# A change to a kernel

A Trainium2 kernel in raw Bass. Each change is traced through the code before it is run; then its result is given, and at the end why.

## The inputs

The reference program's inputs, by name, type and shape:

~~~text
L0_attn_hidden_states: float32 [1, 1024, 512]
L0_attn_qkv_w: float32 [12288, 512]
L0_attn_out_w: float32 [512, 4096]
L0_attn_gate_w: float32 [4096, 512]
L0_attn_norm_w: float32 [4096]
L0_ffn_gate_w: float32 [8, 512]
L0_ffn_lora_A: float32 [8, 64, 512]
L0_ffn_lora_B: float32 [8, 512, 64]
L1_attn_Wq: float32 [512, 4096]
L1_attn_bq: float32 [4096]
L1_attn_Wk: float32 [512, 4096]
L1_attn_bk: float32 [4096]
L1_attn_Wv: float32 [512, 4096]
L1_attn_bv: float32 [4096]
L1_attn_Wo: float32 [4096, 512]
L1_attn_bo: float32 [512]
L1_attn_gq: float32 [128]
L1_attn_gk: float32 [128]
L1_ffn_gate_w: int32 [512, 1792]
L1_ffn_gate_z: int32 [4, 1792]
L1_ffn_gate_s: float32 [4, 1792]
L1_ffn_up_w: int32 [512, 1792]
L1_ffn_up_z: int32 [4, 1792]
L1_ffn_up_s: float32 [4, 1792]
L1_ffn_down_w: int32 [1792, 512]
L1_ffn_down_z: int32 [14, 512]
L1_ffn_down_s: float32 [14, 512]
~~~

## The kernel

This version passes the check below. Parts that the changes do not touch are left out, as marked.

~~~python
from contextlib import ExitStack
import numpy as np
import concourse.bass as bass
from concourse import mybir
F32 = mybir.dt.float32
F32R = mybir.dt.float32r
I32 = mybir.dt.int32
U32 = mybir.dt.uint32
ACT = mybir.ActivationFunctionType
ALU = mybir.AluOpType
AX_X = mybir.AxisListType.X
ds = bass.ds
P = 128
TOK = 1024
NT = TOK // P
D = 512
KB = D // P
HALF = 512
HEADS = 32
HD = 128
LN_EPS = 1e-5
CHUNK = P
CH = HALF // CHUNK
# ... lines 24 to 34 left out
def wait(eng, sem, value):
    if isinstance(value, int) and value <= 0:
        return
    eng.wait_ge(sem, value)
# ... lines 39 to 44 left out
class Shared:
    def __init__(self, nc, ctx):
        def sb(name, shape, dt=F32):
            return ctx.enter_context(nc.sbuf_tensor(name, shape, dt))
# ... lines 49 to 57 left out
        self.rstd = sb("ln_rstd", [P, NT])
        self.power = sb("power", [P, NT])
class LayerNorm:
    def __init__(self, nc, ctx, name, sh):
        def sem(s):
            return ctx.enter_context(nc.semaphore(f"{name}_{s}"))
        self.sh = sh
# ... lines 65 to 74 left out
    def link(self, dve, ins):
        self.chained += 1
        ins.then_inc(self.chain, 1)
        dve.wait_ge(self.chain, self.chained)
    def tile_stats(self, dve, t):
        sh = self.sh
        self.chained += 1
        dve.bn_stats(sh.stats[:, t, :], sh.x_nat[:, t, :]).then_inc(self.chain, 1)
        self.stats_at[t] = self.chained
    def half_stats(self, dve, j):
        for t in range(j * CH, (j + 1) * CH):
            if t in self.input_at:
                dve.wait_ge(self.chain, self.input_at[t])
            self.tile_stats(dve, t)
        for t in range(j * CH, (j + 1) * CH):
            self.aggregate(dve, t)
    def vector_stats(self, dve, t):
        self.tile_stats(dve, t)
        if t:
            self.aggregate(dve, t - 1)
        if t == NT - 1:
            self.aggregate(dve, t)
            for u in range(CH):
                self.vector_norm(dve, u)
    def aggregate(self, dve, t):
        sh = self.sh
        dve.wait_ge(self.chain, self.stats_at[t])
        ins = dve.bn_aggr(sh.mv[:, t, :], sh.stats[:, t, :])
        self.chained += 1
        ins.then_inc(self.chain, 1)
        if (t + 1) % CH == 0:
            dve.wait_ge(self.chain, self.chained)
            half = slice(t + 1 - CH, t + 1)
            dve.tensor_scalar(sh.var[:, half], sh.mv[:, half, 1], LN_EPS, None, ALU.add).then_inc(self.var_ready, 1)
    def pool_root(self, pool, halves=(0, 1)):
        sh = self.sh
        for j in halves:
            half = slice(j * CH, (j + 1) * CH)
            pool.wait_ge(self.var_ready, j + 1)
            pool.tensor_tensor(sh.rstd[:, half], sh.var[:, half], sh.power[:, half], ALU.pow).then_inc(self.root, 1)
    def vector_norm(self, dve, t):
        sh = self.sh
        dve.wait_ge(self.root, t // CH + 1)
        dve.tensor_scalar(sh.x_nat[:, t, :], sh.x_nat[:, t, :], sh.mv[:, t, 0:1], sh.rstd[:, t:t + 1],
                          ALU.subtract, ALU.mult).then_inc(self.normed, 1)
    def tensor_transpose(self, pe, banks, t):
        sh = self.sh
# ... lines 122 to 132 left out
    def vector_low(self, dve, banks, t):
        cut = slice(t * P, (t + 1) * P)
        dve.wait_ge(self.tr, t + 1)
        dve.wait_ge(self.hi, t + 1)
        dve.tensor_tensor(self.sh.xT_lo[:, :, cut], banks[t % len(banks)].rearrange("p (k n) -> p k n", k=KB),
                          f(self.sh.xT_hi[:, :, cut]), ALU.subtract).then_inc(self.lo, 1)
    def vector(self, dve, banks, start=0, end=NT + 1, lowered=0):
        for t in range(start, end):
            if CH <= t < NT:
                self.vector_norm(dve, t)
            if t > lowered:
                self.vector_low(dve, banks, t - 1)
def l0_attention(nc, sh, ln, ew, aw, x, xT, w, ow, norm_w, decay_in, expert_weights):
# ... lines 146 to 169 left out
    with ExitStack() as ctx:
        def sb(name, shape, dt=F32):
            return ctx.enter_context(nc.sbuf_tensor(f"a_{name}", shape, dt))
        def bank(name, shape):
            return ctx.enter_context(nc.psum_tensor(f"a_{name}", shape, F32))
        def sem(name):
            return ctx.enter_context(nc.semaphore(f"a_{name}"))
# ... lines 177 to 212 left out
        sq_sum = sb("sq_sum", [P, TOK])
# ... lines 214 to 248 left out
        y_done, y_added = sem("y_done"), sem("y_added")
# ... lines 250 to 257 left out
        xT_raw = [gated, squares, sq_sum, q_dec]
# ... lines 259 to 265 left out
        def last_two(h):
            return isinstance(h, int) and h >= HEADS - 2
        def made(g, pair, p):
            first = isinstance(g, int) and g == 0 and pair == KV
# ... lines 270 to 340 left out
        def _(pool):
# ... lines 342 to 346 left out
            pool.memset(sh.power[:, :], -0.5).then_inc(zeroed, 1)
            def raw(pair, row, cut):
                return w_raw[PARTS[pair][row]][:, cut, :]
            def weight_sums(g, pair):
# ... lines 351 to 354 left out
                pool.tensor_tensor(to[S1], raw(pair, 1, LOWER), raw(pair, 1, UPPER), ALU.add).then_inc(w_summed, 1)
# ... lines 356 to 387 left out
            pool.memset(sq_sum[:, :], 0.0).then_inc(zeroed, 1)
            pool.wait_ge(zeroed, 6)
            def half_out(h, b, j):
                cut = slice(j * HALF, (j + 1) * HALF)
                if isinstance(h, int) and h == HEADS - 1:
# ... lines 393 to 398 left out
                if not (isinstance(h, int) and h == HEADS - 1):
                    add_squares(h, j)
            def add_squares(h, j):
# ... lines 402 to 404 left out
                pool.tensor_tensor(sq_sum[:, cut], sq_sum[:, cut], squares[:, cut], ALU.add).then_inc(sq_added, 1)
            def step(h, b, attention, project, output, split):
# ... lines 407 to 423 left out
                if isinstance(h, int) and h == HEADS - 2:
# ... lines 425 to 433 left out
            pool.tensor_tensor(rms[:, :], ms[:, :], sh.power[:, :], ALU.pow).then_inc(rms_ready, 1)
            pool.wait_ge(const_in, 32)
            pool.wait_ge(half_added, CH)
            for t in range(CH, NT):
                pool.wait_ge(normalised, t - CH + 1)
                pool.tensor_tensor(sh.x_nat[:, t, :], sh.x_nat[:, t, :], acc[:, t, :], ALU.add).then_inc(added, 1)
            ln.pool_root(pool, (0,))
        @block.scalar
        def _(act):
# ... lines 443 to 445 left out
            def weight_high(g, pair, n):
                act.wait_ge(w_in[pair], 32 * (g + 1))
                wait(act, proj, NP * (g - 1) + len(ORDER) * (pair + 1))
                if n == L_A1:
                    t = PARTS[pair][0]
                    hi, from_ = w_hi[t][:, :, :], w_raw[t][:, :, :]
                elif n == L_A22:
                    t = PARTS[pair][1]
                    hi, from_ = w_hi[t][:, UPPER, :], w_raw[t][:, UPPER, :]
                else:
                    cut = {L_S12: slice(0, 4), L_S3: in_s[S3], L_S4: in_s[S4]}[n]
                    hi, from_ = s_hi[pair][:, cut, :], s_raw[pair][:, cut, :]
                    act.wait_ge(w_summed, 8 * g + 4 * pair + {L_S12: S2, L_S3: S3, L_S4: S4}[n])
                act.activation(hi, from_, ACT.Copy).then_inc(w_hi_done, 1)
# ... lines 460 to 468 left out
            weight_high(0, KV, L_A1)
            tokens_high(*X_PARTS[:KB])
            weight_high(0, KV, L_S12)
            weight_high(0, KV, L_A22)
            tokens_high(*X_PARTS[KB:])
            weight_high(0, KV, L_S3)
            weight_high(0, KV, L_S4)
# ... lines 476 to 510 left out
            def sigmoids(g, bg, s):
# ... lines 512 to 514 left out
                if s % 4 == 0 and not (isinstance(g, int) and g == 0 and pair == KV):
# ... lines 516 to 534 left out
            def step(h, b, attention, project, output, split):
                for s in range(NG):
# ... lines 537 to 547 left out
                    for at, pair, g in ((s, QG, h + 1), (s - 4, KV, h + 2)):
                        if (project, split)[pair == KV] and 0 <= at < 3:
                            for n in STAGES[at]:
                                weight_high(g, pair, n)
# ... lines 552 to 556 left out
                if isinstance(h, int) and h == HEADS - 2:
# ... lines 558 to 565 left out
            act.wait_ge(y_added, NT * (HEADS - 1))
# ... lines 567 to 569 left out
        def _(pe):
            def product(g, pair, p):
# ... lines 572 to 603 left out
                if isinstance(g, int) and g == 0 and pair == KV:
# ... lines 605 to 641 left out
            def output_tile(h, b, t):
                pe.wait_ge(ga_lo_done, 2 * h + t // CH + 1)
                pe.wait_ge(ow_lo_done, h + 1)
                wait(pe, y_added, NT * h + (t - 3 if t and last_two(h) else t))
                if isinstance(h, int) and h == HEADS - 2 and t == 1:
# ... lines 647 to 652 left out
            def step(h, b, attention, project, output, split):
                for s in range(NG):
                    if attention:
                        if isinstance(h, int) and h == 0 and s == 0:
# ... lines 657 to 663 left out
                    if project:
                        for p in (FIRST_PRODUCTS if isinstance(h, int) and h == -1 and s < 4 else PRODUCTS)[s % 4]:
# ... lines 666 to 668 left out
                    if isinstance(h, int) and h == HEADS and s == CH - 1:
                        mean_squares()
            def mean_squares():
                pe.wait_ge(sq_added, 2 * HEADS)
                for t in range(NT):
                    last = pe.matmul(s_ps[:, t:t + 1], sq_sum[:, t * P:(t + 1) * P], ones[:, :], start=True,
# ... lines 675 to 678 left out
        def _(dve):
# ... lines 680 to 712 left out
            def decay_q(h, b):
# ... lines 714 to 716 left out
                dve.tensor_tensor(q_dec[:, :].rearrange("p (c n) -> p c n", n=CHUNK),
                                  q_T[b][:, :].rearrange("p (c n) -> p c n", n=CHUNK),
                                  q_decay[b].broadcast_to([P, NT, CHUNK]), ALU.mult).then_inc(q_decayed, 1)
            def blocks(g, bg, kind):
                dve.wait_ge(silu, 6 * g + K1_S)
                wait(dve, kv_moved, MOVED * g)
                dve.transpose(kv_blocks[:, :, kind, :, :].rearrange("p r t y -> p t r y"),
                              (k_T[bg], v_T)[kind][:, :].rearrange("p (t r x) -> p t r x", r=GROUPS, x=BLK)).then_inc(
                    kv_blocked, 1)
            def mask_scores(h, b, j):
                dve.wait_ge(scored, 2 * h + j + 1)
                wait(dve, attn, 2 * (h - 1) + j + 1)
                dve.tensor_tensor(s_masked[:, j * HALF:(j + 1) * HALF].rearrange("p (c n) -> p c n", n=CHUNK),
                                  s_ps[:, :].rearrange("p (c n) -> p c n", n=CHUNK),
                                  mask[b].broadcast_to([P, CH, CHUNK]), ALU.mult).then_inc(masked, 1)
            def states(h, b, j):
                dve.wait_ge(upd, 2 * h + j + 1)
                wait(dve, attn, 2 * h)
                for c in range(j * CH, min((j + 1) * CH, NT - 1)):
# ... lines 736 to 738 left out
                    else:
                        dve.wait_ge(state_done, 7 * h + c)
                        ins = dve.scalar_tensor_tensor(out=state[:, c + 1, :], in0=state[:, c, :],
                                                       scalar=chunk_decay[b], in1=u,
                                                       op0=ALU.mult, op1=ALU.add)
                    ins.then_inc(state_done, 1)
            def gate_out(h, b, j):
# ... lines 746 to 749 left out
                dve.scalar_tensor_tensor(out=gated[:, cut], in0=o_ps[:, :], scalar=norm_sb[:, ds(h, 1)],
                                         in1=gate_T[b][:, cut], op0=ALU.mult, op1=ALU.mult).then_inc(gated_done, 1)
            def combine(g, bg, pair, n):
# ... lines 753 to 766 left out
                dve.tensor_tensor(to, onto, c_ps[n in (C22, C12)][:, :], ALU.add).then_inc(combined, 1)
            def activate(g, bg, n):
# ... lines 769 to 773 left out
                dve.tensor_tensor(to, to if from_ is None else from_, sig_tmp[(n - 1) % 2][:, :],
                                  ALU.mult).then_inc(silu, 1)
# ... lines 776 to 791 left out
            def add_output(h, t):
                dve.wait_ge(y_done, NT * h + t + 1)
                wait(dve, y_added, NT * (h - 1) + t + 1)
                dve.tensor_tensor(acc[:, t, :], acc[:, t, :], y_bank(h, t)[:, :], ALU.add).then_inc(y_added, 1)
            def step(h, b, attention, project, output, split):
                for s in range(NG):
# ... lines 798 to 811 left out
                    if output and not (isinstance(h, int) and h == HEADS and s >= CH):
                        add_output(h - 1, s)
                    if isinstance(h, int) and h == HEADS and s == CH - 1:
                        dve.wait_ge(ms_done, 1)
                        dve.tensor_scalar(ms[:, :], s_ps[:, 0:NT], 1.0 / (HEADS * HD), L0_EPS, ALU.mult,
                                          ALU.add).then_inc(ms_ready, 1)
# ... lines 818 to 820 left out
            dve.wait_ge(y_added, NT * (HEADS - 1) + CH)
            for t in range(CH):
                dve.scalar_tensor_tensor(out=sh.x_nat[:, t, :], in0=acc[:, t, :], scalar=rms[:, t:t + 1],
                                         in1=sh.x_nat[:, t, :], op0=ALU.mult, op1=ALU.add).then_inc(half_added, 1)
            dve.wait_ge(half_added, CH)
            ln.half_stats(dve, 0)
            for t in range(CH, NT):
                dve.wait_ge(added, t - CH + 1)
                dve.wait_ge(y_done, NT * (HEADS - 1) + t + 1)
                ln.chained += 1
                dve.scalar_tensor_tensor(out=sh.x_nat[:, t, :], in0=y_bank(HEADS - 1, t)[:, :], scalar=rms[:, t:t + 1],
                                         in1=sh.x_nat[:, t, :], op0=ALU.mult, op1=ALU.add).then_inc(ln.chain, 1)
                ln.input_at[t] = ln.chained
# ... lines 834 to 836 left out
class ExpertWeights:
    def __init__(self, nc, ctx):
        def sb(name, n, dt=F32R):
            return ctx.enter_context(nc.sbuf_tensor(f"e_{name}", [P, KB, n], dt))
        def sem(name):
            return ctx.enter_context(nc.semaphore(f"e_{name}"))
# ... lines 843 to 860 left out
def l0_experts(nc, sh, ln_in, ln, ew, lora_b, aw, next_weights):
    with ExitStack() as ctx:
        def sb(name, shape, dt=F32):
            return ctx.enter_context(nc.sbuf_tensor(f"e_{name}", shape, dt))
        def bank(name):
            return ctx.enter_context(nc.psum_tensor(f"e_{name}", [P, HALF], F32))
        def sem(name):
            return ctx.enter_context(nc.semaphore(f"e_{name}"))
# ... lines 869 to 891 left out
        ln_banks = [t[:, :] for t in t_ps]
# ... lines 893 to 897 left out
        y_ready, y_added = sem("y_ready"), sem("y_added")
# ... lines 899 to 906 left out
        def _(pool):
            pool.iota(order_i[:, :], pattern=[[-1, EXPERTS]], base=EXPERTS,
                      channel_multiplier=0).then_inc(order_ready, 1)
            ln_in.pool_root(pool, (1,))
            ew.split_low(pool, 2)
            for kind in range(3):
                aw.split_low(pool, 0, 0, kind)
            ln.pool_root(pool)
        @block.scalar
        def _(act):
# ... lines 917 to 919 left out
            for do, t in ORDER:
                if do == "x":
                    ln_in.scalar_high(act, ln_banks, t)
# ... lines 923 to 933 left out
            for kind in range(3):
                aw.split_high(act, 0, 0, kind)
# ... lines 936 to 942 left out
        def _(pe):
# ... lines 944 to 950 left out
            def route(j):
                pe.wait_ge(ln_in.lo, CH * (j + 1))
# ... lines 953 to 957 left out
            def down(t):
                pe.wait_ge(ln_in.lo, t + 1)
# ... lines 960 to 962 left out
            for do, t in ORDER:
                if do == "x":
                    ln_in.tensor_transpose(pe, ln_banks, t)
# ... lines 966 to 974 left out
            for i in range(NT + 1):
# ... lines 976 to 983 left out
                if i >= 1:
# ... lines 985 to 987 left out
                    if t >= 2:
                        pe.wait_ge(y_added, t - 1)
# ... lines 990 to 992 left out
        def _(dve):
            link = ln.link
            wide = [P, NT, EXPERTS]
            for t in range(CH):
                ln_in.vector_norm(dve, t)
            for t in range(CH):
                ln_in.vector_low(dve, ln_banks, t)
            ln_in.half_stats(dve, 1)
            ln_in.vector(dve, ln_banks, CH, CH + 1, CH)
            ln_in.vector(dve, ln_banks, CH + 1)
            dve.wait_ge(order_ready, 1)
            link(dve, dve.tensor_copy(order[:, 0, :], order_i[:, :]))
            dve.wait_ge(logits_ready, 1)
            lg_t = lg[:, 0:NT * EXPERTS].rearrange("p (t e) -> p t e", e=EXPERTS)
            link(dve, dve.tensor_reduce(total[:, :, :], lg_t, AX_X, ALU.max))
# ... lines 1008 to 1010 left out
            link(dve, dve.tensor_reduce(total[:, :, :], prob[:, :, :], AX_X, ALU.add))
            link(dve, dve.reciprocal(total[:, :, :], total[:, :, :]))
            link(dve, dve.tensor_tensor(prob[:, :, :], prob[:, :, :], total[:, :, :].broadcast_to(wide), ALU.mult))
            for n in range(2):
                link(dve, dve.tensor_reduce(top[n][:, :, :], prob[:, :, :], AX_X, ALU.max))
                link(dve, dve.tensor_tensor(place[:, :, :], prob[:, :, :], top[n][:, :, :].broadcast_to(wide),
                                            ALU.is_equal))
                link(dve, dve.tensor_tensor(place[:, :, :], place[:, :, :], order[:, :, :].broadcast_to(wide),
                                            ALU.mult))
                link(dve, dve.tensor_reduce(first[:, :, :], place[:, :, :], AX_X, ALU.max))
                link(dve, dve.tensor_tensor(chosen[n][:, :, :], place[:, :, :], first[:, :, :].broadcast_to(wide),
                                            ALU.is_equal))
                if n == 0:
                    link(dve, dve.scalar_tensor_tensor(out=prob[:, :, :], in0=chosen[0][:, :, :], scalar=-2.0,
                                                       in1=prob[:, :, :], op0=ALU.mult, op1=ALU.add))
            link(dve, dve.tensor_tensor(total[:, :, :], top[0][:, :, :], top[1][:, :, :], ALU.add))
            link(dve, dve.reciprocal(total[:, :, :], total[:, :, :]))
            for n in range(2):
                link(dve, dve.tensor_tensor(top[n][:, :, :], top[n][:, :, :], total[:, :, :], ALU.mult))
                link(dve, dve.tensor_tensor(chosen[n][:, :, :], chosen[n][:, :, :],
                                            top[n][:, :, :].broadcast_to(wide), ALU.mult))
            link(dve, dve.tensor_tensor(weight[:, :, :], chosen[0][:, :, :], chosen[1][:, :, :], ALU.add))
            for i in range(NT + 2):
                if i < NT:
# ... lines 1035 to 1037 left out
                    dve.tensor_tensor(scaled[i % 2][:, :].rearrange("p (e r) -> p e r", e=EXPERTS),
                                      h_sb[:, i, :].rearrange("p (e r) -> p e r", e=EXPERTS),
                                      weight[:, i, :].unsqueeze(2).broadcast_to([P, EXPERTS, RANK]),
                                      ALU.mult).then_inc(h_scaled, 1)
# ... lines 1042 to 1048 left out
                if i >= 2:
                    t = i - 2
                    dve.wait_ge(y_ready, t + 1)
                    dve.tensor_tensor(sh.x_nat[:, t, :], sh.x_nat[:, t, :], y_ps[t % 2][:, :],
                                      ALU.add).then_inc(y_added, 1)
                    dve.wait_ge(y_added, t + 1)
                    ln.vector_stats(dve, t)
L1_EPS = 1e-6
KQV = 3 * HD
class AttentionWeights:
    def __init__(self, nc, ctx):
# ... lines 1060 to 1063 left out
        self.w_in, self.hi_done, self.lo_done, self.proj = (
            ctx.enter_context(nc.semaphore(f"b_{name}"))
# ... lines 1066 to 1074 left out
    def split_high(self, act, h, b, kind):
        cut = slice(kind * HD, (kind + 1) * HD)
# ... lines 1077 to 1079 left out
    def split_low(self, pool, h, b, kind):
        cut = slice(kind * HD, (kind + 1) * HD)
        pool.wait_ge(self.w_in, 16 * (h + 1))
        pool.wait_ge(self.hi_done, 3 * h + kind + 1)
# ... lines 1084 to 1086 left out
def l1_attention(nc, sh, ln_in, ln, aw, mlp, w, ow, bias, bo, gains):
    with ExitStack() as ctx:
        def sb(name, shape, dt=F32):
            return ctx.enter_context(nc.sbuf_tensor(f"b_{name}", shape, dt))
        def bank(name, shape):
            return ctx.enter_context(nc.psum_tensor(f"b_{name}", shape, F32))
        def sem(name):
            return ctx.enter_context(nc.semaphore(f"b_{name}"))
        BATCH = 2
        NB = NT // BATCH
        BLK = 32
        GROUPS = P // BLK
        MOVED = 16 * GROUPS * BATCH
        BOUNCES = 4
        bounce = [nc.dram_tensor(f"bounce{k}", (GROUPS, BLK, GROUPS, NT * BLK), F32) for k in range(BOUNCES)]
        WIDE = BATCH * P
        aw.place(ctx, 1)
        w_hi, w_lo = aw.hi, aw.lo
        ow_raw = sb("ow_raw", [P, D])
        ow_hi = [sb(f"ow_hi{b}", [P, D], F32R) for b in range(2)]
        ow_lo = [sb(f"ow_lo{b}", [P, D], F32R) for b in range(2)]
        bias_sb = [sb(f"bias{b}", [P, KQV]) for b in range(2)]
        nat_first = [sb(f"nat0{b}", [P, BATCH, KQV]) for b in range(2)]
        nat_rest = [sb(f"nat{i}", [P, BATCH, KQV]) for i in range(1, NB)]
        kq_blocks = [sb(f"kq_blocks{i}", [P, GROUPS, 2, BATCH, BLK]) for i in range(2)]
        kq_bounce = [nc.dram_tensor(f"kq_bounce{i}", (GROUPS, BLK, GROUPS, 2 * BATCH * BLK), F32) for i in range(2)]
# ... lines 1113 to 1119 stand in the diff
        q_hi = [sb(f"q_hi{b}", [P, TOK], F32R) for b in range(2)]
        q_lo = [sb(f"q_lo{b}", [P, TOK], F32R) for b in range(2)]
        v_hi = [sb(f"v_hi{b}", [P, NT, HD], F32R) for b in range(2)]
        v_lo = [sb(f"v_lo{b}", [P, NT, HD], F32R) for b in range(2)]
        prob = [sb(f"prob{i}", [P, TOK]) for i in range(2)]
        blocks = [sb(f"blocks{i}", [P, GROUPS, NT, BLK]) for i in range(2)]
        shift = sb("shift", [P, NT])
        row_sum = sb("row_sum", [P, NT])
        row_inv = sb("row_inv", [P, NT])
        pT_hi = [mlp.pT0[0], sb("pT_hi1", [P, GROUPS, BATCH, NT, BLK], F32R)]
        pT_lo = [mlp.pT0[1], sb("pT_lo1", [P, GROUPS, BATCH, NT, BLK], F32R)]
# ... lines 1131 to 1133 left out
        gain = sb("gain", [P, 1])
# ... lines 1135 to 1140 left out
        ln_banks = [s[:, j * HALF:(j + 1) * HALF] for s in s_ps for j in range(2)]
# ... lines 1142 to 1145 left out
        squared, means_done, rstd_ready = sem("squared"), sem("means_done"), sem("rstd_ready")
# ... lines 1147 to 1157 left out
        y_done, y_added = sem("y_done"), sem("y_added")
        const_in, gain_and_bias = sem("const_in"), sem("gain_and_bias")
        def peeled(h, *which):
            return isinstance(h, int) and h in which
        def y_bank(h, t):
            return y_odd if t % 2 else y_ps[:, :]
        def nat_of(bg, i):
            return nat_rest[i - 1] if i else nat_first[bg]
        def project_bank(g, t):
            return y_ps[:, 0:KQV] if peeled(g, 0) and t % 2 else pj[:, 0:KQV]
# ... lines 1168 to 1177 left out
        def scored_in(h, cur, s):
            if not cur:
                return ()
            if peeled(h, HEADS - 1):
# ... lines 1182 to 1187 left out
        def prepared(h, b, nxt, more, s):
            i = s // 2 + 1
            if i < NB:
# ... lines 1191 to 1215 left out
        def by_group(tile):
            return tile[:, 0:WIDE].rearrange("p (g u q) -> p g u q", g=GROUPS, u=BATCH)
        def by_tile(tile):
            return tile[:, :].rearrange("p (u g q) -> p g u q", g=GROUPS, u=BATCH)
        def in_blocks(cut):
            return cut.rearrange("p (u r x) -> p u r x", u=BATCH, r=GROUPS)
        def from_blocks(i, kind):
            return kq_raw[i % 2][:, :, kind, :, :].rearrange("p r u x -> p u r x")
        block = ctx.enter_context(nc.Block())
        @block.sync
        def _(sp):
# ... lines 1227 to 1232 left out
            def move(h, t):
                i, u = t // BATCH, t % BATCH
                if u == 0:
                    wait(sp, pv, NB * h + i - 1)
# ... lines 1237 to 1242 left out
            def move_kq(g, i):
                sp.wait_ge(kq_written, 16 * (NB * g + i + 1))
                sp.sem_inc(room, 1)
                wait(sp, kq_lo_done, NB * g + i - 1)
# ... lines 1247 to 1268 left out
            sp.dma_start(gain_in[:, :], gains).then_inc(const_in, 16)
            aw.load(sp, w, 1)
            load_bias(1, 1)
            sp.dma_start(bo_sb[:, :], bo.partition_broadcast(P)).then_inc(const_in, 16)
            steps(sp, step)
            sp.wait_ge(pv, NB * HEADS - 1)
            mlp.load(sp, 0, 0)
# ... lines 1276 to 1286 stand in the diff
                pool.tensor_tensor(v_lo[bg][:, BATCH * i:BATCH * (i + 1), :], nat_of(bg, i)[:, :, 2 * HD:],
                                   f(v_hi[bg][:, BATCH * i:BATCH * (i + 1), :]), ALU.subtract).then_inc(v_lo_done, 1)
            def kq_low(g, bg, i):
                cut = slice(i * WIDE, (i + 1) * WIDE)
                pool.wait_ge(kq_hi_done, 2 * (NB * g + i + 1))
                pool.tensor_tensor(in_blocks(k_lo[bg][:, cut]), from_blocks(i, 0), f(in_blocks(k_hi[bg][:, cut])),
                                   ALU.subtract)
                pool.tensor_tensor(in_blocks(q_lo[bg][:, cut]), from_blocks(i, 1), f(in_blocks(q_hi[bg][:, cut])),
                                   ALU.subtract).then_inc(kq_lo_done, 1)
            def prob_lo(h, i, part):
                pool.wait_ge(pT_hi_done, 2 * NB * h + 2 * i + part + 1)
# ... lines 1298 to 1300 left out
            def step(h, b, cur, rest, nxt, more):
                for s in range(NT):
# ... lines 1303 to 1310 left out
                    if split_batch(h, cur, rest, s):
                        prob_lo(*split_batch(h, cur, rest, s), 1)
                    if cur and s == 3:
                        pool.wait_ge(ow_in, 16 * (h + 1))
                        pool.wait_ge(ow_hi_done, h + 1)
                        wait(pool, y_done, NT * (h - 1))
                        pool.tensor_tensor(ow_lo[b][:, :], ow_raw[:, :], f(ow_hi[b][:, :]),
                                           ALU.subtract).then_inc(ow_lo_done, 1)
# ... lines 1319 to 1332 stand in the diff
                cut = slice(i * WIDE, (i + 1) * WIDE)
                act.wait_ge(kq_moved, 16 * GROUPS * (NB * g + i + 1))
                wait(act, scored, NT * (g - 1))
                scaled = kq_raw[i % 2][:, :, 1, :, :].rearrange("p r u x -> p r (u x)")
                act.activation(scaled, scaled, ACT.Copy, scale=gain[:, 0:1]).then_inc(kq_hi_done, 1)
                act.activation(in_blocks(k_hi[bg][:, cut]), from_blocks(i, 0), ACT.Copy)
                act.wait_ge(kq_hi_done, 2 * (NB * g + i) + 1)
                act.activation(in_blocks(q_hi[bg][:, cut]), from_blocks(i, 1), ACT.Copy).then_inc(kq_hi_done, 1)
            def write_kq(g, i):
                act.wait_ge(kq_blocked, 2 * (NB * g + i + 1))
                wait(act, kq_written, 16 * (NB * g + i))
                wait(act, kq_moved, 16 * GROUPS * (NB * g + i - 1))
# ... lines 1345 to 1347 left out
            def v_high(g, bg, i):
                act.wait_ge(taken, NT * g + BATCH * (i + 1))
                wait(act, pv, NB * (g - 1))
                act.activation(v_hi[bg][:, BATCH * i:BATCH * (i + 1), :], nat_of(bg, i)[:, :, 2 * HD:],
                               ACT.Copy).then_inc(v_hi_done, 1)
            def out_hi(h, i):
                act.wait_ge(pv, NB * h + i + 1)
                wait(act, y_done, NT * h + BATCH * (i - 1))
                act.activation(by_tile(o_hi[i % 2]), by_group(o_ps), ACT.Copy).then_inc(o_hi_done, 1)
            def scale_kq(g, bg, i):
                act.wait_ge(rstd_ready, NB * g + i + 1)
                for u in range(BATCH):
                    for k in range(2):
                        part = nat_of(bg, i)[:, u, k * HD:(k + 1) * HD]
                        last = act.activation(part, part, ACT.Copy, scale=rstd[bg][:, BATCH * i + u, k:k + 1])
                last.then_inc(kq_scaled, 1)
            def prob_hi(h, i, part):
                act.wait_ge(moved[i % 2], MOVED * (2 * h + i // 2 + 1))
                wait(act, pv, NB * h + i - 1)
# ... lines 1367 to 1378 left out
            def step(h, b, cur, rest, nxt, more):
                if peeled(h, -1):
# ... lines 1381 to 1413 left out
        def _(pe):
            def project_tile(g, bg, t):
                if peeled(g, 0):
                    for u in range(3 * t, min(3 * t + 3, NT)):
                        ln_in.tensor_transpose(pe, ln_banks, u)
                    pe.wait_ge(ln_in.lo, t + 1)
                pe.wait_ge(w_lo_done, 3 * (g + 1))
                wait(pe, taken, NT * g + (t - 1 if peeled(g, 0) else t))
# ... lines 1422 to 1426 left out
            def values(h, b, i, part):
                pe.wait_ge(pT_lo_done, 2 * NB * h + 2 * i + part + 1)
                if part == 0:
                    pe.wait_ge(v_lo_done, NB * (h + 1))
                    wait(pe, o_lo_done, NB * h + i)
# ... lines 1432 to 1437 left out
            def scores(h, b, t):
                if t == 0:
                    pe.wait_ge(kq_lo_done, NB * (h + 1))
# ... lines 1441 to 1447 left out
            def output_tile(h, b, t):
                i, at = t // BATCH, (t % BATCH) * P
                pe.wait_ge(o_lo_done, NB * h + i + 1)
                pe.wait_ge(ow_lo_done, h + 1)
                wait(pe, y_added, NT * h + t - 1)
# ... lines 1453 to 1468 left out
        def _(dve):
            def take(g, bg, t):
                i, u = t // BATCH, t % BATCH
                if peeled(g, 0) and t < 2:
                    ln_in.vector(dve, ln_banks, (0, 4)[t], (4, 7)[t])
                dve.wait_ge(proj, NT * g + t + 1)
                if t == 0:
                    dve.wait_ge(bias_in[bg], 8 * g + 16 - 8 * bg)
                if u == 0:
                    before = NB * (g - 1 if i else g - 2) + i + 1
                    wait(dve, kq_blocked, 2 * before)
                    wait(dve, v_lo_done, before)
                dve.tensor_tensor(nat_of(bg, i)[:, u, :], project_bank(g, t), bias_sb[bg][:, :], ALU.add).then_inc(taken, 1)
                if peeled(g, 0) and t == 1:
# ... lines 1483 to 1493 stand in the diff
                for k in range(2):
                    dve.transpose(kq_blocks[i % 2][:, :, k, :, :].rearrange("p c u x -> p u c x"),
                                  nat_of(bg, i)[:, :, k * HD:(k + 1) * HD].rearrange(
                                      "p u (c y) -> p u c y", c=GROUPS)).then_inc(kq_blocked, 1)
            def maxima(h, b, t):
                dve.wait_ge(scored, NT * h + t + 1)
                dve.tensor_reduce(shift[:, t:t + 1], s_ps[t % 2][:, :], AX_X, ALU.max, negate=True).then_inc(shift_done, 1)
            def transpose_blocks(h, t):
# ... lines 1502 to 1505 left out
            def invert_sums(h, i):
                cut = slice(i * BATCH, (i + 1) * BATCH)
                dve.wait_ge(exp_done, NT * h + BATCH * (i + 1))
                wait(dve, y_added, NT * (h - 1) + BATCH * (i + 1))
                dve.reciprocal(row_inv[:, cut], row_sum[:, cut]).then_inc(inv_done, 1)
            def out_lo(h, i):
                dve.wait_ge(o_hi_done, NB * h + i + 1)
                dve.tensor_tensor(by_tile(o_lo[i % 2]), by_group(o_ps), f(by_tile(o_hi[i % 2])),
                                  ALU.subtract).then_inc(o_lo_done, 1)
            def add_output(h, b, t):
                dve.wait_ge(y_done, NT * h + t + 1)
                dve.wait_ge(inv_done, NB * h + t // BATCH + 1)
                if peeled(h, 0):
                    dve.wait_ge(gain_and_bias, t + 2)
                wait(dve, y_added, NT * (h - 1) + t + 1)
                dve.scalar_tensor_tensor(out=sh.x_nat[:, t, :], in0=y_bank(h, t), scalar=row_inv[:, t:t + 1],
                                         in1=sh.x_nat[:, t, :], op0=ALU.mult, op1=ALU.add).then_inc(y_added, 1)
            def step(h, b, cur, rest, nxt, more):
# ... lines 1524 to 1530 stand in the diff
                    q = quarter(h, b, cur, rest, s)
                    ready = prepared(h, b, nxt, more, s)
                    if turned(h, b, nxt, s):
                        turn_kq(*turned(h, b, nxt, s))
                    if rest and s == 0:
                        transpose_blocks(h - 1, NT - 1)
                    if cur and s:
                        transpose_blocks(h, s - 1)
# ... lines 1539 to 1543 left out
                        means(ready[0], ready[2])
                    if projected(h, b, nxt, more, s):
                        take(*projected(h, b, nxt, more, s))
                    if peeled(h, -1):
                        dve.wait_ge(ln_in.tr, s + 1)
                        dve.tensor_tensor(sh.x_nat[:, s, :], sh.x_nat[:, s, :], bo_sb[:, :], ALU.add).then_inc(
                            gain_and_bias, 1)
                    for t in scored_in(h, cur, s):
# ... lines 1552 to 1561 stand in the diff
        with ExitStack() as earlier:
            self.pT0 = [earlier.enter_context(nc.sbuf_tensor(f"pT_{n}0", [P, 4, 2, NT, P // 4], F32R)) for n in ("hi", "lo")]
        self.nc, self.ctx = nc, ctx
        self.raw_w, self.raw_z, self.raw_s = [], [], []
        self.place(0)
        self.w, self.z, self.s = w, z, s
        self.down = (down_w, down_z, down_s)
        self.raw_in = [[ctx.enter_context(nc.semaphore(f"m_raw_in{b}{i}")) for i in range(3)]
# ... lines 1570 to 1575 left out
    def load(self, sp, j, b):
        for i in range(3):
            wait(sp, self.scaled, 3 * (j - 2) + i + 1)
            if i == DOWN:
# ... lines 1580 to 1588 left out
def l1_mlp(nc, sh, ln_in, ln, mlp, out):
    FB = mlp.w.shape[0]
    with ExitStack() as ctx:
        def sb(name, shape, dt=F32):
            return ctx.enter_context(nc.sbuf_tensor(f"m_{name}", shape, dt))
        def bank(name):
            return ctx.enter_context(nc.psum_tensor(f"m_{name}", [P, HALF], F32))
        def sem(name):
            return ctx.enter_context(nc.semaphore(f"m_{name}"))
# ... lines 1598 to 1614 left out
        y_done, y_added = sem("y_done"), sem("y_added")
# ... lines 1616 to 1618 left out
        ln_banks = [b[:, :] for b in (g_ps[1], u_ps[1], *y_ps)]
# ... lines 1620 to 1629 left out
        def _(sp):
            mlp.load(sp, 1, 1)
            with sp.Fori(2, FB - 1, 2) as j:
                mlp.load(sp, j, 0)
                mlp.load(sp, j + 1, 1)
            for t in range(NT):
                sp.wait_ge(ln.normed, t + 1)
                sp.dma_start(out[t * P:(t + 1) * P, :], sh.x_nat[:, t, :]).then_inc(stored, 16)
            sp.wait_ge(stored, 16 * NT)
        @block.gpsimd
        def _(pool):
# ... lines 1641 to 1646 stand in the diff
                    wait(pool, y_done, NT * (j - 1))
                else:
                    wait(pool, prod, 4 * (j - 1))
                pool.tensor_tensor(w_lo[b][i][:, :], deq[i][:, :], f(w_hi[b][i][:, :]), ALU.subtract).then_inc(dq_lo, 1)
            def act_low(j, b, half):
                cut = slice(half * HALF, (half + 1) * HALF)
                pool.wait_ge(a_hi_done, 2 * j + half + 1)
                wait(pool, y_done, NT * (j - 1))
                pool.tensor_tensor(a_lo[b][:, cut], act_f[half][:, :], f(a_hi[b][:, cut]),
                                   ALU.subtract).then_inc(a_lo_done, 1)
            def step(j, b, products, output, prepare):
                for q in range(4):
                    if products and q == 2:
                        act_low(j, b, 0)
                    if prepare and q < 3:
                        dequantise(j + 1, 1 - b, q)
                if products:
                    act_low(j, b, 1)
                else:
                    for t in range(1, NT, 2):
                        pool.wait_ge(y_copied, t // 2 + 1)
# ... lines 1668 to 1675 stand in the diff
        def _(act):
            def weight_high(j, b, i):
                act.wait_ge(scaled, 3 * j + i + 1)
                if i == DOWN:
                    wait(act, y_done, NT * (j - 1))
                else:
                    wait(act, prod, 4 * (j - 1))
                act.activation(w_hi[b][i][:, :], deq[i][:, :], ACT.Copy).then_inc(dq_hi, 1)
# ... lines 1684 to 1692 left out
            def step(j, b, products, output, prepare):
                for q in range(4):
# ... lines 1695 to 1697 left out
                        act_high(j, b, 0)
                    if prepare and q < 3:
                        weight_high(j + 1, 1 - b, q)
                if products:
                    act_high(j, b, 1)
                else:
                    for t in range(1, NT, 2):
                        act.wait_ge(y_done, NT * (FB - 1) + t + 1)
# ... lines 1706 to 1713 stand in the diff
        def _(pe):
            def product(j, b, q):
# ... lines 1716 to 1722 stand in the diff
                wait(pe, (silu_done, act_done)[kind], 2 * (j - 1) + half + 1)
                out_ps = (g_ps, u_ps)[kind][half]
                cut = slice(half * HALF, (half + 1) * HALF)
                for k in range(KB):
                    col = slice(k * P, (k + 1) * P)
                    last = three_pass(pe, out_ps[:, :], w_hi[b][kind][:, col], w_lo[b][kind][:, col],
                                      sh.xT_hi[:, k, cut], sh.xT_lo[:, k, cut], k == 0, k == KB - 1)
                last.then_inc(prod, 1)
            def output_tile(j, b, t):
                pe.wait_ge(a_lo_done, 2 * j + t // CH + 1)
                pe.wait_ge(dq_lo, 3 * j + 3)
                if isinstance(j, int) and j == FB - 1 and t >= 2:
                    pe.wait_ge(*((y_added, NT * j + t // 2) if t % 2 == 0 else (y_copied, t // 2)))
                else:
                    wait(pe, y_added, NT * j + max(t - 1, 0))
                cut = slice(t * P, (t + 1) * P)
                three_pass(pe, y_ps[t % 2][:, :], a_hi[b][:, cut], a_lo[b][:, cut], w_hi[b][DOWN][:, :],
                           w_lo[b][DOWN][:, :], True, True).then_inc(y_done, 1)
# ... lines 1741 to 1749 left out
        def _(dve):
# ... lines 1751 to 1754 left out
            def activate(j, half):
                dve.wait_ge(sig_done, 2 * j + half + 1)
                dve.tensor_tensor(sig[half][:, :], sig[half][:, :], g_ps[half][:, :], ALU.mult).then_inc(silu_done, 1)
# ... lines 1758 to 1760 left out
                dve.tensor_tensor(act_f[half][:, :], sig[half][:, :], u_ps[half][:, :], ALU.mult).then_inc(act_done, 1)
            def add_output(j, t):
                dve.wait_ge(y_done, NT * j + t + 1)
                wait(dve, y_added, NT * (j - 1) + t + 1)
                dve.tensor_tensor(sh.x_nat[:, t, :], sh.x_nat[:, t, :], y_ps[t % 2][:, :], ALU.add).then_inc(y_added, 1)
            def step(j, b, products, output, prepare):
                for q in range(4):
# ... lines 1768 to 1770 left out
                        activate(j, q // 2)
                    if output:
                        add_output(j - 1, 2 * q)
                        if products:
                            add_output(j - 1, 2 * q + 1)
                        else:
                            dve.wait_ge(y_added, NT * (FB - 1) + q + 1)
                            ln.vector_stats(dve, 2 * q)
# ... lines 1779 to 1788 stand in the diff
def transformer(nc, a, out):
    with ExitStack() as ctx:
        sh = Shared(nc, ctx)
        ln = [LayerNorm(nc, ctx, f"ln{i}", sh) for i in range(4)]
        aw = AttentionWeights(nc, ctx)
        with ExitStack() as layer:
            ew = ExpertWeights(nc, layer)
            l0_attention(nc, sh, ln[0], ew, aw, a["x"], a["xT"], a["w0"], a["ow0"], a["norm_w"], a["decay"],
                         (a["router"], a["lora_a"]))
            l0_experts(nc, sh, ln[0], ln[1], ew, a["lora_b"], aw, a["w1"])
        mlp = MlpWeights(nc, ctx, a["mlp_w"], a["mlp_z"], a["mlp_s"], a["down_w"], a["down_z"], a["down_s"])
        l1_attention(nc, sh, ln[1], ln[2], aw, mlp, a["w1"], a["ow1"], a["bias1"], a["bo"], a["gains"])
        l1_mlp(nc, sh, ln[2], ln[3], mlp, out)
# ... lines 1802 to 1828 left out
def kernel(**inputs):
# ... lines 1830 to 1833 left out
    aps = {k: nc.dram_tensor(f"in_{k}", v.shape, mybir.dt.from_np(v.dtype), kind="ExternalInput").ap()
           for k, v in arrays.items()}
    out = nc.dram_tensor("out", (TOK, D), F32, kind="ExternalOutput").ap()
# ... lines 1837 to 1839 left out
~~~

## The check

Each version is built for the chip and then run in the instruction-level simulator with its race detector on. The run must end, and the outputs must be finite and agree with the reference within bounds. A version can fail by a data race, a semaphore race, a deadlock, NaN or inf, wrong values, a read of memory that it has not written, or a refusal by the build. The simulator fills memory that was never written with NaN and refuses most reads of bytes that still belong to an earlier tile.

## Change 1, to the kernel above

~~~diff
--- before.py
+++ after.py
@@ -1113,7 +1113,6 @@
         kq_raw = [sb(f"kq_raw{i}", [P, GROUPS, 2, BATCH, BLK]) for i in range(2)]
         sq = sb("sq", [P, BATCH, 2, HD])
         sq_sum = sb("sq_sum", [P, BATCH, 2])
-        mean_sq = sb("mean_sq", [P, BATCH, 2])
         rstd = [sb(f"rstd{b}", [P, NT, 2]) for b in range(2)]
         k_hi = [sb(f"k_hi{b}", [P, TOK], F32R) for b in range(2)]
         k_lo = [sb(f"k_lo{b}", [P, TOK], F32R) for b in range(2)]
@@ -1276,11 +1275,11 @@
         @block.gpsimd
         def _(pool):
             def inverse_rms(g, bg, i):
-                pool.wait_ge(means_done, 2 * (NB * g + i + 1))
+                pool.wait_ge(means_done, NB * g + i + 1)
                 wait(pool, kq_scaled, NB * (g - 2) + i + 1)
-                pool.tensor_tensor(rstd[bg][:, BATCH * i:BATCH * (i + 1), :].rearrange("p t k -> p (t k)"),
-                                   mean_sq[:, :, :].rearrange("p t k -> p (t k)"), sh.power[:, 0:2 * BATCH],
-                                   ALU.pow).then_inc(rstd_ready, 1)
+                pool.tensor_scalar(rstd[bg][:, BATCH * i:BATCH * (i + 1), :].rearrange("p t k -> p (t k)"),
+                                   sq_sum[:, :, :].rearrange("p t k -> p (t k)"), HD * L1_EPS, -0.5,
+                                   ALU.add, ALU.pow).then_inc(rstd_ready, 1)
             def v_low(g, bg, i):
                 pool.wait_ge(v_hi_done, NB * g + i + 1)
                 wait(pool, pv, NB * (g - 1))
@@ -1319,14 +1318,14 @@
                     if nxt and more and s in SPLITS:
                         aw.split_low(pool, h + 2, b, SPLITS[s])
             steps(pool, step)
-            ln.pool_root(pool)
+            ln.pool_root(pool, (0,))
         @block.scalar
         def _(act):
             for t in range(NT):
                 ln_in.scalar_high(act, ln_banks, t)
             def square(g, bg, i):
                 act.wait_ge(taken, NT * g + BATCH * (i + 1))
-                wait(act, means_done, 2 * (NB * g + i))
+                wait(act, means_done, NB * g + i)
                 act.activation(sq[:, :, :, :].rearrange("p t k d -> p t (k d)"), nat_of(bg, i)[:, :, 0:2 * HD],
                                ACT.Square).then_inc(squared, 1)
             def kq_high(g, bg, i):
@@ -1483,11 +1482,8 @@
                     ln_in.vector(dve, ln_banks, 7)
             def means(g, i):
                 dve.wait_ge(squared, NB * g + i + 1)
+                wait(dve, rstd_ready, NB * g + i)
                 dve.tensor_reduce(sq_sum[:, :, :], sq[:, :, :, :], AX_X, ALU.add).then_inc(means_done, 1)
-                dve.wait_ge(means_done, 2 * (NB * g + i) + 1)
-                wait(dve, rstd_ready, NB * g + i)
-                dve.tensor_scalar(mean_sq[:, :, :], sq_sum[:, :, :], 1.0 / HD, L1_EPS, ALU.mult,
-                                  ALU.add).then_inc(means_done, 1)
             def turn_kq(g, bg, i):
                 dve.wait_ge(kq_scaled, NB * g + i + 1)
                 wait(dve, kq_written, 16 * (NB * g + i - 1))
@@ -1524,7 +1520,7 @@
                 if peeled(h, -1):
                     dve.wait_ge(const_in, 32)
                     ln.link(dve, dve.tensor_tensor(gain[:, :], gain_in[:, 0:1], gain_in[:, 1:2], ALU.mult))
-                    dve.tensor_scalar(gain[:, :], gain[:, :], float(HD) ** -0.5, None,
+                    dve.tensor_scalar(gain[:, :], gain[:, :], float(HD) ** 0.5, None,
                                       ALU.mult).then_inc(gain_and_bias, 1)
                     dve.wait_ge(gain_and_bias, 1)
                 for s in range(NT):
@@ -1552,10 +1548,22 @@
                         maxima(h, b, t)
                     if output(h, b, cur, rest, s):
                         add_output(*output(h, b, cur, rest, s))
+                    if peeled(h, HEADS) and s < NT - 1:
+                        statistics(s)
+                        if s == CH - 1:
+                            for t in range(CH):
+                                ln.aggregate(dve, t)
+                            for t in range(CH // 2):
+                                ln.vector_norm(dve, t)
+            def statistics(t):
+                dve.wait_ge(y_added, NT * (HEADS - 1) + t + 1)
+                ln.tile_stats(dve, t)
             steps(dve, step)
-            for t in range(NT):
-                dve.wait_ge(y_added, NT * (HEADS - 1) + t + 1)
-                ln.vector_stats(dve, t)
+            statistics(NT - 1)
+            for t in range(CH, NT):
+                ln.aggregate(dve, t)
+            for t in range(CH // 2, CH):
+                ln.vector_norm(dve, t)
 GATE, UP, DOWN = range(3)
 class MlpWeights:
     def __init__(self, nc, ctx, w, z, s, down_w, down_z, down_s):
@@ -1641,6 +1649,8 @@
             def dequantise(j, b, i):
                 pool.wait_ge(subbed, 3 * j + i + 1)
                 pool.tensor_tensor(deq[i][:, :], deq[i][:, :], raw_s[b][i], ALU.mult).then_inc(scaled, 1)
+                if isinstance(j, int) and j == 0 and i == GATE:
+                    ln_in.pool_root(pool, (1,))
                 pool.wait_ge(dq_hi, 3 * j + i + 1)
                 pool.wait_ge(scaled, 3 * j + i + 1)
                 if i == DOWN:
@@ -1668,8 +1678,9 @@
                         pool.wait_ge(y_added, NT * (FB - 2) + t + 1)
                         pool.tensor_tensor(sh.x_nat[:, t, :], sh.x_nat[:, t, :], y_odd_sb[t // 2][:, :],
                                            ALU.add).then_inc(y_odd, 1)
-            for i in range(3):
-                dequantise(0, 0, i)
+            dequantise(0, 0, GATE)
+            dequantise(0, 0, UP)
+            dequantise(0, 0, DOWN)
             steps(pool, step)
             ln.pool_root(pool)
         @block.scalar
@@ -1706,8 +1717,8 @@
                         act.activation(y_odd_sb[t // 2][:, :], y_ps[t % 2][:, :], ACT.Copy).then_inc(y_copied, 1)
             for t in range(NT):
                 ln_in.scalar_high(act, ln_banks, t)
-                if t in (CH - 1, CH):
-                    weight_high(0, 0, (GATE, UP)[t - CH + 1])
+                if t in (CH - 2, CH - 1):
+                    weight_high(0, 0, (GATE, UP)[t - CH + 2])
             weight_high(0, 0, DOWN)
             steps(act, step)
         @block.tensor
@@ -1716,7 +1727,7 @@
                 half, kind = q // 2, q % 2
                 if isinstance(j, int) and j == 0:
                     if half == 0:
-                        for t in (range(CH + 1), range(CH + 1, NT))[kind]:
+                        for t in (range(CH), range(CH, NT))[kind]:
                             ln_in.tensor_transpose(pe, ln_banks, t)
                     pe.wait_ge(ln_in.lo, CH * (half + 1))
                 pe.wait_ge(dq_lo, 3 * j + kind + 1)
@@ -1779,10 +1790,15 @@
                             dve.wait_ge(y_odd, q + 1)
                             ln.vector_stats(dve, 2 * q + 1)
             subtract_zeros(0, 0, GATE)
-            ln_in.vector(dve, ln_banks, 0, 3)
+            ln_in.vector_low(dve, ln_banks, 0)
             subtract_zeros(0, 0, UP)
-            ln_in.vector(dve, ln_banks, 3)
+            for t in range(1, CH):
+                ln_in.vector_low(dve, ln_banks, t)
+            for t in range(CH, NT):
+                ln_in.vector_norm(dve, t)
             subtract_zeros(0, 0, DOWN)
+            for t in range(CH, NT):
+                ln_in.vector_low(dve, ln_banks, t)
             steps(dve, step)
             for t in range(CH, NT):
                 ln.vector_norm(dve, t)
~~~

### Trace

1. The diff, in order.
- `mean_sq` is removed. `inverse_rms` reads `sq_sum` with a Pool `tensor_scalar` (add, pow), and its `means_done` threshold is halved.
- Attention's `ln.pool_root` is cut to half 0. The threshold in `square` is halved.
- `means` keeps one reduce, with the `rstd_ready` wait ahead of it.
- The gain factor goes from `HD ** -0.5` to `HD ** 0.5`.
- At `peeled(h, HEADS)`, DVE runs `statistics(s)` for s 0..6. At s=3 it also aggregates tiles 0..3 and norms tiles 0 and 1. After `steps` it does statistics 7, aggregates 4..7 and norms 2 and 3.
- In the MLP, `pool_root(pool, (1,))` sits inside `dequantise(0, 0, GATE)`. The three-call loop is written out.
- ACT does weight GATE after t=2 and UP after t=3. PE transposes split 4+4. The DVE lows and norms are reordered.

2. Arithmetic of the scale. The old value was rstd = (S/128 + eps)^-0.5. The new one is (S + 128·eps)^-0.5, which is the old divided by sqrt(128). `scale_kq` applies it for `k in range(2)`, so both k and q shrink and their product shrinks by 128. `kq_high` applies the gain to kind 1 alone; its factor rises from 128^-0.5 to 128^0.5, a ratio of 128. The score is unchanged. V is outside both scalings.

3. Buffers of the RMS chain. For g=0, i=0, `square` waits for no `means_done`, `squared`=1, and the reduce makes `means_done`=1. Pool waits for 1, reads `sq_sum`, and `rstd_ready`=1. At i=1, `square` waits `means_done`>=1 before overwriting `sq`, and the reduce has read it by then. `means` waits `rstd_ready`>=1 before overwriting `sq_sum`, and Pool has read it. At g=1, i=2, all thresholds are 6 before and 7 after, one increment per batch. The last batch follows the same count.
Does the earlier wait create a cycle? `inverse_rms` itself waits only for the earlier `means_done` n and a `kq_scaled` two heads back, and the old second instruction held DVE at the same threshold. None.

4. Is the new Pool operand legal? Both sides are fp32 SBUF views [128, 4], with immediates HD·1e-6 and -0.5. No PSUM is involved. The former instruction used the same `pow` on the same engine in tensor-tensor form. The Trainium skill does not list which forms of `pow` Pool takes; nothing printed forbids the immediate form. Values are sums of squares plus a positive constant, so the base is positive. The writer of `sq_sum` is the DVE reduce under that name.

5. Can `statistics(s)` wait on an `add_output` that DVE issues later? `statistics(0)` needs `y_added`>=8·31+1 and `statistics(6)` needs 8·31+7. The definition of `output` is left out. The printed step calls `add_output` at most once per s. The old code waited for all eight after `steps`, so tile 7 was added by s=7 at the latest. `add_output`'s own waits take tiles in ascending order of `y_added`. One per step in order with tile 7 at or before s=7 forces tile s at or before step s. The wait is behind its producer on the queue in every case.

6. Can the root wait at s=3 hang? `vector_norm(0)` waits `root`>=1, and Pool issues `pool_root(pool, (0,))` only after its whole `steps`. Pool's last visible work there is `prob_lo` of batch 3, part 1. It needs ACT's `prob_hi(31, 3, 1)`, which waits `pv`>=4·31+2 and the moved blocks. Tile 7's blocks were transposed by DVE at s=0. Tile 3 has been added by s=3, so the values of batch 1 and `pv`=4·31+2 exist.
ACT may have `out_hi(31, 2)` first. It needs `pv`=4·31+3 and `y_done`>=8·31+2. `values` for batch 2 needs `o_lo_done`>=4·31+2, which tile 3's output already required. `output_tile` 4 needs `out_lo` 2, which may come later on DVE, but batch 2's values must precede it. `out_hi(31, 3)` needs the values of batch 3, which need Pool's product, so ACT must have queued `prob_hi` of batch 3 ahead of it. The left-out ACT and Pool lines are not guessed at further. The stall unwinds without any later DVE instruction that is printed.

7. LayerNorm data. `tile_stats(0)` follows the `y_added` wait, so it reads landed bytes. The gain link makes `chained`=1, then stats 0..3 give 2..5. `aggregate(t)` waits `stats_at[t]`; the aggregates give 6..9, and at t=3 DVE waits chain>=9 before `var`. The Trainium skill warns that the Vector DRAIN does not protect a same-engine read; these waits do. Pool roots half 0 after `var_ready`=1.
`vector_norm(0)` overwrites `x_nat` tile 0 after its stats completed. Then stats 4..7 give 10..13, and aggregates 4..7 end at 17, waited for before `var` of half 1. `vector_norm(2)` and `(3)` read `mv` landed since chain 9. Adds to tiles 4..7 touch other columns. `stats`, `mv`, `var` and `rstd` halves are disjoint.

8. Does `normed` rising early let the MLP transposes overwrite banks still read by the attention's DVE? `normed` reaches 2 at s=3. The transposes live in the next Block's PE body. What Block exit orders is not printed. Passing transitions write at once in a new Block: Pool's `iota` into `order_i` has no wait, and l1's loads of `gain_in` and bias have none. Their addresses are not printed, so that is suggestive only. Some risk remains, without a line showing a race.

9. MLP start-up, cycle check. DVE: subtract GATE (`subbed`=1), low 0. Pool: multiply GATE (`scaled`=1), then root half 1 with `var_ready`>=2, already produced in attention, so `root`=2, then a wait for `dq_hi`>=1. PE transposes 0..3 on `normed` 1..4. ACT does high 0..2 and then GATE, so `dq_hi`=1. Pool makes `dq_lo`=1 and goes to UP, where DVE subtracted UP after low 0. ACT does high 3 and then UP.
DVE does lows 1..3, so `lo`=4, then norms 4..7 with `root`>=2, which Pool met before any `dq_hi` wait. PE's first product has `lo`>=4 and `dq_lo`>=1, and then it transposes 4..7. DVE subtracts DOWN and does lows 4..7. ACT does high 4..7 and then DOWN. No closed loop.

10. Banks and counts. `ln_banks` has four: `g_ps[1]`, `u_ps[1]` and two `y_ps`. Transposes 0..3 fill them. Product 0 goes to `g_ps[0]`, outside the set. Transposes 4..7 come after PE's wait for `lo`>=4, so every bank has been read. Products on half 1 wait `lo`>=8. The `lo` order is 0, 1..3, 4..7, with eight increments; `normed` has 4 in attention and 4 here. `pool_root` (1,) is issued once, since only j==0 and GATE match; the loop body's `dequantise(j+1, ...)` never has j=0.

11. Forecast. No printed line gives a certain fault. The riskiest new access is DVE's normalisation at s=3, while Pool and PE still run the last head; it is closed by the `root` wait, which needs only work already released by tile 3. The remaining doubts are the immediate `pow` form on Pool and what Block exit orders. A pass is expected.

Verdict before the run: it passes the check (chance of passing: 80 in 100).

### Result

The version was refused by the build.

~~~text
AssertionError: tensor_scalar on nc.gpsimd: op0=add and op1=pow must each be one of bypass, add, subtract, mult, max, min, is_equal, is_gt, is_ge, is_le, is_lt, the Pool engine's TENSOR_SCALAR op set (neuron-cc: NCC_IXCG966 "Instruction engine check failed (Pool)"; a bit-vector op pair is a Vector-engine-only form there, NCC_IBIR766). not_equal and the bit-vector ops run on nc.vector.tensor_scalar; divide, pow, mod and abs_max on neither engine's tensor_scalar
  line 1171, in steps: one(h)
  line 1169, in one: step(h, h % 2, 0 <= h < HEADS, h >= 1, 0 <= h + 1 < HEADS, h + 2 < HEADS)
  line 1309, in step: inverse_rms(*prepared(h, b, nxt, more, s))
  line 1280, in inverse_rms: pool.tensor_scalar(rstd[bg][:, BATCH * i:BATCH * (i + 1), :].rearrange("p t k -> p (t k)"),
~~~

## Trying a fix

The message says that Pool's `tensor_scalar` accepts neither op outside its list, and op1=pow is outside it. The change set this off in `inverse_rms`, where a `tensor_tensor` with `ALU.pow` became a `tensor_scalar` with `ALU.add, ALU.pow`; step 4 took that form as allowed. The same message rules out moving the pair to DVE's `tensor_scalar`. A repair can add `HD * L1_EPS` to `sq_sum` with an accepted op, and then raise to -0.5 through `sh.power` in the `tensor_tensor` form that the passing kernel used. Both fit on Pool, so `means` keeps its single reduce and `mean_sq` stays removed. The power reads what the add writes, so a completion count between them is needed. `means_done` cannot serve unchanged, since `square` counts it once per batch. The other printed `ALU.pow` uses are `tensor_tensor`.

~~~diff
--- before.py
+++ after.py
@@ -1144,4 +1144,5 @@
         taken = sem("taken")
         squared, means_done, rstd_ready = sem("squared"), sem("means_done"), sem("rstd_ready")
+        eps_added = sem("eps_added")
         kq_scaled, kq_hi_done, kq_lo_done = sem("kq_scaled"), sem("kq_hi_done"), sem("kq_lo_done")
         kq_blocked, kq_written, kq_moved = sem("kq_blocked"), sem("kq_written"), sem("kq_moved")
@@ -1277,8 +1278,10 @@
             def inverse_rms(g, bg, i):
                 pool.wait_ge(means_done, NB * g + i + 1)
+                pool.tensor_scalar(sq_sum[:, :, :], sq_sum[:, :, :], HD * L1_EPS, None, ALU.add).then_inc(eps_added, 1)
                 wait(pool, kq_scaled, NB * (g - 2) + i + 1)
-                pool.tensor_scalar(rstd[bg][:, BATCH * i:BATCH * (i + 1), :].rearrange("p t k -> p (t k)"),
-                                   sq_sum[:, :, :].rearrange("p t k -> p (t k)"), HD * L1_EPS, -0.5,
-                                   ALU.add, ALU.pow).then_inc(rstd_ready, 1)
+                pool.wait_ge(eps_added, NB * g + i + 1)
+                pool.tensor_tensor(rstd[bg][:, BATCH * i:BATCH * (i + 1), :].rearrange("p t k -> p (t k)"),
+                                   sq_sum[:, :, :].rearrange("p t k -> p (t k)"), sh.power[:, 0:2 * BATCH],
+                                   ALU.pow).then_inc(rstd_ready, 1)
             def v_low(g, bg, i):
                 pool.wait_ge(v_hi_done, NB * g + i + 1)
~~~

Pool's scalar form now holds only an add, and the power returns to the form that built before. `eps_added` rises once per batch and orders the two instructions; `rstd_ready` still follows both, so the next reduce cannot overwrite `sq_sum` early. New risks are one more semaphore and the in-place add. The refusal came before any run, so a hidden fault may show, chiefly DVE's `root` wait at s=3 of the last step. A pass is likelier than not. Chance of passing: 77 in 100.

The patched version stopped with an error in the simulator.

~~~text
RuntimeError: Attempt to update semaphore #184 m_stored but uncleared and last updated by a_half_added
~~~

### A second try, on top of the first

The run shows that the first fault is gone, because the version now builds, but the first patch fell short by adding a semaphore. The message says that `m_stored` sits on semaphore #184, last updated by `a_half_added` and never cleared. Change 1 adds no semaphore; `eps_added` is the only new one, so it likely moved the numbering until `stored` fell on a number that the first attention had used. The allocation itself is left out. A repair can order Pool's add before its power without another semaphore. `means_done` can carry both: for batch n counted from 0, DVE's reduce makes it 2n+1 and Pool's add makes it 2n+2. Pool then waits for 2n+1 before the add and 2n+2 before the power, and `square` needs only the previous reduce, 2n-1.

~~~diff
--- before.py
+++ after.py
@@ -1144,5 +1144,4 @@
         taken = sem("taken")
         squared, means_done, rstd_ready = sem("squared"), sem("means_done"), sem("rstd_ready")
-        eps_added = sem("eps_added")
         kq_scaled, kq_hi_done, kq_lo_done = sem("kq_scaled"), sem("kq_hi_done"), sem("kq_lo_done")
         kq_blocked, kq_written, kq_moved = sem("kq_blocked"), sem("kq_written"), sem("kq_moved")
@@ -1277,8 +1276,8 @@
         def _(pool):
             def inverse_rms(g, bg, i):
-                pool.wait_ge(means_done, NB * g + i + 1)
-                pool.tensor_scalar(sq_sum[:, :, :], sq_sum[:, :, :], HD * L1_EPS, None, ALU.add).then_inc(eps_added, 1)
+                pool.wait_ge(means_done, 2 * (NB * g + i) + 1)
+                pool.tensor_scalar(sq_sum[:, :, :], sq_sum[:, :, :], HD * L1_EPS, None, ALU.add).then_inc(means_done, 1)
                 wait(pool, kq_scaled, NB * (g - 2) + i + 1)
-                pool.wait_ge(eps_added, NB * g + i + 1)
+                pool.wait_ge(means_done, 2 * (NB * g + i + 1))
                 pool.tensor_tensor(rstd[bg][:, BATCH * i:BATCH * (i + 1), :].rearrange("p t k -> p (t k)"),
                                    sq_sum[:, :, :].rearrange("p t k -> p (t k)"), sh.power[:, 0:2 * BATCH],
@@ -1329,5 +1328,5 @@
             def square(g, bg, i):
                 act.wait_ge(taken, NT * g + BATCH * (i + 1))
-                wait(act, means_done, NB * g + i)
+                wait(act, means_done, 2 * (NB * g + i) - 1)
                 act.activation(sq[:, :, :, :].rearrange("p t k d -> p t (k d)"), nat_of(bg, i)[:, :, 0:2 * HD],
                                ACT.Square).then_inc(squared, 1)
~~~

The set of semaphores is again that of the passing kernel, so #184 should no longer be shared this way. Each batch adds two to `means_done`. The increment that `square` leaves uncounted is Pool's, and Pool issues it after waiting for the counted reduce; the next reduce waits for `squared` and `rstd_ready`. A new risk is two engines raising one semaphore. Chance of passing: 82 in 100.

The patched version passed the check.

The run confirms the split into add and power with two counts of `means_done` per batch; the patched version was not run on a chip. It cures the fault for the check and keeps the change's single DVE reduce, but gives up the single Pool instruction for two with a wait between them. That `eps_added` shifted the numbering remains a guess at left-out lines, though removing it ended that error. No other printed place needs mending.

## Why change 1 failed

The deciding rule comes from the message: an op set belongs to one instruction on one engine, and `pow` is on neither engine's `tensor_scalar`. Before the change, the `tensor_tensor` form with the tile of -0.5 as exponent kept these lines legal. The assertion fires while the kernel is being traced, so neither the simulator nor its race detector ran.

The second message gives another rule: a semaphore number that one name has left raised and uncleared is refused when another name updates it.

On a chip. The build refuses this version, so no program exists and nothing reaches a chip.

The trace in hindsight. Step 4 went wrong. It asked whether the Pool operand is legal, then relied on "nothing printed forbids the immediate form", taking silence as permission and carrying legality over from `tensor_tensor` to `tensor_scalar`. Its remark that the former instruction used "the same `pow` on the same engine in tensor-tensor form" notes the change of form but gives no support for the new one. The printed code gave a warning: every printed `ALU.pow` in the passing kernel sits in a Pool `tensor_tensor` with `sh.power`, and the memset tile of -0.5 has no other printed use than to supply that exponent, while no `tensor_scalar` shown uses `pow`. That hints at the limit; the list itself comes from the message. Step 11 named the form as a doubt but ranked it below the normalisation at s=3.

The waits at s=3 of step 6 and the Block-exit doubt of step 8 concern lines that the patched version keeps, and its run passed.

To carry over. When a change moves an op to another instruction or another engine, check each op against the set for that instruction on that engine: `pow` is accepted in Pool's `tensor_tensor` and refused in `tensor_scalar` on Pool and on the Vector engine alike.
